# A change to a kernel

A Trainium2 kernel in raw Bass. Each change is traced through the code before it is run; then its result is given, and at the end why.

## The inputs

From the reference program:

~~~python
kernel_name = 'mk_flamingo_gated_d2_seqx_r8_35eef1'
~~~

The reference program's inputs, by name, type and shape:

~~~text
x: float32 [128, 64, 128]
ctx_1024: float32 [128, 64, 128]
g_xattn: float32 [2]
g_ffn: float32 [2]
L0_xattn_Wq: float32 [128, 128]
L0_xattn_bq: float32 [128]
L0_xattn_Wk: float32 [128, 128]
L0_xattn_bk: float32 [128]
L0_xattn_Wv: float32 [128, 128]
L0_xattn_bv: float32 [128]
L0_xattn_Wo: float32 [128, 128]
L0_xattn_bo: float32 [128]
L0_ffn_Wr: float32 [128, 8]
L0_ffn_br: float32 [8]
L0_ffn_W1: float32 [8, 128, 512]
L0_ffn_b1: float32 [8, 512]
L0_ffn_W2: float32 [8, 512, 128]
L0_ffn_b2: float32 [8, 128]
L0_ffn_gamma: float32 [128]
L0_ffn_beta: float32 [128]
L0_ffn_token_mask: int32 [4, 256]
L1_ffn_sim_matrix: float32 [128, 16]
L1_ffn_gates: float32 [16]
L1_ffn_q_proj: float32 [16, 128, 128]
L1_ffn_k_proj: float32 [16, 128, 128]
L1_ffn_v_proj: float32 [16, 128, 128]
L1_ffn_o_proj: float32 [16, 128, 128]
~~~

## The kernel

This version passes the check below. Parts that the changes do not touch are left out, as marked.

~~~python
from contextlib import ExitStack
import concourse.bass as bass
from concourse import mybir
ALU = mybir.AluOpType
ACT = mybir.ActivationFunctionType
F32 = mybir.dt.float32
BF16 = mybir.dt.bfloat16
I32 = mybir.dt.int32
U32 = mybir.dt.uint32
AX = mybir.AxisListType
P = 128
B, SEQ, DM = 128, 64, 128
N = B * SEQ
T = N // P
NH = 16
HD = DM // NH
SCALE = float(HD) ** -0.5
G = 4
E0, F0 = 8, 512
# ... lines 20 to 24 left out
EPS = 1e-5
BAND = 4
# ... lines 27 to 32 stand in the diff
C = 2
def build(nc, x, ctx_in, g_xattn, g_ffn, Wq, bq, Wk, bk, Wv, bv, Wo, bo, Wr, br, W1, b1, W2, b2,
          gamma, beta, token_mask, sim_matrix, gates, q_proj, k_proj, v_proj, o_proj, out):
    with ExitStack() as stack:
        def sb(name, shape, dt=F32):
            return stack.enter_context(nc.sbuf_tensor(name, shape, dt))
        def sem(name):
            return stack.enter_context(nc.semaphore(name))
        x_d = x.rearrange("b s d -> (b s) d").rearrange("(t p) d -> p t d", p=P)
        out_d = out.rearrange("b s d -> (b s) d").rearrange("(t p) d -> p t d", p=P)
# ... lines 43 to 50 left out
        before = sb("before", [P, P], BF16)
# ... lines 52 to 76 left out
        bv_sb = sb("bv_sb", [P, 2, DM])
        bo_sb = sb("bo_sb", [P, DM])
        br_sb = sb("br_sb", [P, E0])
# ... lines 80 to 82 left out
        tg = sb("tg", [P, 4])
        tgbo = sb("tgbo", [P, DM])
        xres = sb("xres", [P, T, DM])
        hres = sb("hres", [P, T, DM])
        stats = sb("stats", [P, 3, 6])
        mv = sb("mv", [P, 3, 2])
        veps = sb("veps", [P, 3])
        root = sb("root", [P, 3])
        squares = sb("squares", [P, 1])
        norm = sb("norm", [P, 1])
        xn = sb("xn", [P, DM])
# ... lines 94 to 98 left out
        vx = sb("vx", [P, 2, 2, G, 2, 2, W1COL])
        es = sb("es", [P, 2, G, 2, 2 * SEQ])
        mx = sb("mx", [P, NH])
        pT = sb("pT", [P, 2, G, P])
# ... lines 103 to 105 left out
        ytmp = sb("ytmp", [P, DM])
        hn = sb("hn", [P, DM])
        hT = sb("hT", [P, P])
        lg = sb("lg", [P, E0])
        mx8 = sb("mx8", [P, 8])
        ix8 = sb("ix8", [P, 8], U32)
        topv = sb("topv", [P, T, 2])
        topi = sb("topi", [P, T, 2])
# ... lines 114 to 170 left out
        rw = sb("rw", [P, T, E1])
# ... lines 172 to 188 left out
        result = sb("result", [P, 2, DM])
        psS = stack.enter_context(nc.psum_tensor("psS", [P, G, 512], F32))
        psT = stack.enter_context(nc.psum_tensor("psT", [P, 512], F32))
        psP = stack.enter_context(nc.psum_tensor("psP", [P, 512], F32))
        psR = stack.enter_context(nc.psum_tensor("psR", [P, 512], F32))
        psO = stack.enter_context(nc.psum_tensor("psO", [P, 512], F32))
        o_ps = psO[:, 0:NH * W1COL].rearrange("p (h w) -> p h w", w=W1COL)
        y_ps = psO[:, 272:400]
# ... lines 197 to 206 left out
        variances = sem("variances")
        roots = sem("roots")
        x_norm = sem("x_norm")
        xc_ps = sem("xc_ps")
        xc_sb = sem("xc_sb")
        proj = sem("proj")
        qx_w = sem("qx_w")
        kT_w = sem("kT_w")
        vx_w = sem("vx_w")
        scores = sem("scores")
        shifted = sem("shifted")
        probs = sem("probs")
        pT_ps = sem("pT_ps")
        pT_sb = sem("pT_sb")
        av = sem("av")
        o_norm = sem("o_norm")
        oT_p = sem("oT_p")
        oT_s = sem("oT_s")
        y_p = sem("y_p")
        y_s = sem("y_s")
        h_norm = sem("h_norm")
        h_kept = sem("h_kept")
        hT_p = sem("hT_p")
        hT_s = sem("hT_s")
        lg_p = sem("lg_p")
        lg_s = sem("lg_s")
        top = sem("top")
        top_kept = sem("top_kept")
# ... lines 235 to 263 left out
        rw_s = sem("rw_s")
        ewts = sem("ewts")
        xs_s = sem("xs_s")
        xsT_p = sem("xsT_p")
        xsT_s = sem("xsT_s")
        qkv_p = sem("qkv_p")
        qkv_s = sem("qkv_s")
# ... lines 271 to 279 left out
        ao_s = sem("ao_s")
        z_p = sem("z_p")
        z_s = sem("z_s")
        res_s = sem("res_s")
        res_out = [sem(f"res_out{j}") for j in range(2)]
# ... lines 285 to 290 left out
        def number(k, off):
            return off if k is None else k * 2 + off
        def tile(a, k, off):
            if k is None:
                return a[:, off]
            half = a[:, :, :].rearrange("p (k j) d -> p k j d", j=2)
            return half[:, bass.ds(k + off // 2, 1), off % 2, :].rearrange("p o d -> p (o d)")
# ... lines 298 to 303 stand in the diff
            hi -= (hi - lo + 1) % 2
            for s in range(first, lo):
                step(None, s)
            with engine.Fori(0, (hi - lo + 1) // 2) as k:
                for j in range(2):
                    step(k, lo + j)
            for s in range(hi + 1, last + 1):
                step(None, s)
# ... lines 312 to 323 left out
        def _(sp):
            for s in LOOPED:
                sp.sem_inc(s, C)
            for dst, src in LOADS:
                sp.dma_start(dst, src).then_inc(loads, 16)
# ... lines 329 to 358 left out
            with sp.Fori(0, E0 // 2) as k:
                for j in range(2):
                    sp.wait_ge(yrow_ps, k * (2 * XT) + C)
                    one = bass.ds(k, 1)
                    sp.dma_start(w1_sb[:, j, :], w1_d[one, j].rearrange("o c f -> (o c) f")).then_inc(w_in[j], 16)
                    sp.dma_start(w2_sb[:, j, :, :], w2_d[one, j].rearrange("o p f c -> (o p) f c")).then_inc(w_in[j], 16)
                    with nc.allow_non_contiguous_dma(reason="one bias per partition"):
                        sp.dma_start(b1_sb[:, j, :], b1_d[one, j].rearrange("o p f -> (o p) f")).then_inc(w_in[j], 16)
                    sp.dma_start(b2_sb[:, j, :], b2_d[one, j].rearrange("o q c -> (o q) c").broadcast_to([P, DM])).then_inc(w_in[j], 16)
                    for m in range(XT):
                        t = j * XT + m
                        if t >= 2:
                            sp.wait_ge(rT_ps, k * (2 * XT) + t - 1 + C)
                        else:
                            sp.wait_ge(rT_ps, k * (2 * XT) + C)
                        sp.dma_start(rows_in[:, t % 2, :, :], in_d[one, j, m].rearrange("o p r d -> (o p) r d")).then_inc(rows_in_s[t % 2], 16)
# ... lines 375 to 378 left out
            for s in rows_out_s:
                sp.wait_ge(s, 16 * XT * (E0 // 2) + C)
            def load_ctx2(k, off):
                i = number(k, off)
                after(sp, xc_ps, T + i - 1)
                sp.dma_start(ctok[:, off % 2, :], tile(ctx_d, k, off)).then_inc(ctx_s[off % 2], 16)
                after(sp, vx_w, 2 * T + i * 2 - 2)
                half = ctxdup_d.rearrange("s (k j) b d -> s k j b d", j=2)[:, :, off % 2]
# ... lines 387 to 399 stand in the diff
        def _(pool):
            steps = []
# ... lines 402 to 415 left out
            for h in range(2):
                rows = slice(h * SEQ, (h + 1) * SEQ)
# ... lines 418 to 424 left out
                           allow_small_or_imprecise_dtypes=True))
            make(pool.iota(caps[:, :], pattern=[[CAP, E0]], base=0, channel_multiplier=0,
# ... lines 427 to 444 stand in the diff
            with pool.Fori(0, T // RING) as k:
# ... lines 446 to 465 left out
            def step(k, off):
                n = number(k, off)
                after(pool, variances, T + 5 + n + 5)
                pool.tensor_tensor(root[:, :], veps[:, :], powr[:, 0:3], ALU.pow).then_inc(roots, 1)
                if k is not None or 0 <= off + 4 < T:
                    xt = tile(xres, k, off + 4)
                    after(pool, moe_n, n + 5)
                    pool.sem_inc(taken, 1)
                    pool.tensor_tensor(moen[:, :], moen[:, :], tggamma[:, :], ALU.mult)
                    pool.tensor_tensor(xt, xt, tgbeta[:, :], ALU.add).then_inc(x2_s, 1)
                    after(pool, x2_s, 2 * n + 9)
                    pool.sem_inc(taken, 1)
                    pool.tensor_tensor(xt, xt, moen[:, :], ALU.add).then_inc(x2_s, 1)
                if k is not None or 0 <= off < T:
                    after(pool, squares_s, n + 1)
                    after(pool, lg_s, T + n)
                    pool.tensor_tensor(norm[:, :], squares[:, :], powr[:, 0:1], ALU.pow).then_inc(norm_s, 1)
                    after(pool, h_norm, T + n + 1)
                    pool.sem_inc(taken, 1)
                    pool.tensor_copy(tile(hres, k, off), hn[:, :]).then_inc(h_kept, 1)
                if k is not None or 0 <= off + 6 < T:
                    fetch(k, off + 6)
# ... lines 488 to 492 left out
        def _(dve):
            dve.wait_ge(made, MADE)
            dve.wait_ge(loads, 16 * len(LOADS))
            dve.tensor_reduce(headmask4[:, :], ident[:, :].rearrange("p (g h d) -> p h g d", g=G, h=4),
                              AX.XY, ALU.add).then_inc(prep, 1)
            dve.wait_ge(prep, 1)
            for b in range(2):
                dve.tensor_copy(headmask[:, b, :, :], headmask4[:, :].unsqueeze(2).broadcast_to([P, 4, SEQ])).then_inc(prep, 1)
            dve.tensor_copy(ident_bf[:, :], ident[:, :]).then_inc(prep, 1)
            dve.tensor_copy(ones_bf[:, :], ones[:, :]).then_inc(prep, 1)
            dve.memset(vx[:, :, :, :, :, :, :], 0.0).then_inc(prep, 1)
            dve.wait_ge(prep, 6)
            for h in range(2):
                dve.memset(vx[h * SEQ:(h + 1) * SEQ, :, :, :, :, h, HD].rearrange("p u b g h -> p (u b g h)"), 1.0).then_inc(prep, 1)
            dve.wait_ge(tanhs, 1)
            dve.tensor_scalar(tgbo[:, :], bo_sb[:, :], tg[:, 0:1], None, ALU.mult).then_inc(prep, 1)
            dve.wait_ge(prep, 9)
            dve.tensor_copy(mx[:, 0:1], tg[:, 0:1]).then_inc(consts, 1)
            dve.memset(mv[:, :, :], 1.0)
# ... lines 512 to 522 stand in the diff
            def norm_heads():
                dve.reciprocal(rc[:, :], o_ps[:, :, HD])
                dve.drain()
                dve.tensor_tensor(osb[:, :, :], o_ps[:, :, 0:HD], rc[:, :].unsqueeze(2).broadcast_to([P, NH, HD]),
                                  ALU.mult).then_inc(o_norm, 1)
            def step(k, off):
                n = number(k, off)
# ... lines 530 to 536 stand in the diff
                    for b in range(2):
                        q = psP[:, b * SEQ:(b + 1) * SEQ].unsqueeze(1).broadcast_to([P, 4, SEQ])
# ... lines 539 to 598 stand in the diff
            dve.wait_ge(simprep, 3)
            dve.tensor_tensor(simn[:, :], sim_sb[:, :], simsq[:, :], ALU.mult)
            dve.wait_ge(tanhs, 2)
            dve.tensor_scalar(sig[:, :], sig[:, :], 1.0, None, ALU.add)
# ... lines 603 to 607 left out
            dve.wait_ge(top_kept, 2 * T + C)
            dve.tensor_tensor(dist[:, :], topv[:, :, 0], topv[:, :, 1], ALU.subtract).then_inc(routes_d, 1)
# ... lines 610 to 628 left out
            def count(op, against):
# ... lines 630 to 720 left out
            def add_bias(k, t):
# ... lines 722 to 724 left out
                dve.tensor_tensor(rows_out[:, t % 2, :, :], yb[t % 2][:, 0:2 * P].rearrange("p (r d) -> p r d", r=2),
                                  b2_sb[:, t // XT, :].unsqueeze(1).broadcast_to([P, 2, DM]), ALU.add).then_inc(yrow_sb, 1)
            with dve.Fori(0, E0 // 2) as k:
                for t in range(2 * XT):
# ... lines 729 to 736 left out
                        dve.wait_ge(w_in[t // XT], k * 64 + 64 + C)
# ... lines 738 to 744 stand in the diff
                if has(4):
                    gt = tile(gate, k, off + 4)
# ... lines 747 to 755 stand in the diff
                    after(dve, xc_ps, T + n + 3)
                    after(dve, scores, T + n + 2)
                    if has(3):
                        after(dve, x2_s, 2 * n + 8)
                    for b in range(2):
                        q = psP[:, b * SEQ:(b + 1) * SEQ].unsqueeze(1).broadcast_to([P, 4, SEQ])
                        dve.tensor_tensor(qx[:, b, :, :], q, headmask[:, b, :, :], ALU.mult).then_inc(qx_w, 1)
# ... lines 763 to 777 left out
                if has(-1):
                    dve.scalar_tensor_tensor(lgr[:, :], lg_ps, norm[:, 0:1], sig[:, :], ALU.mult, ALU.subtract).then_inc(lg_s, 1)
# ... lines 780 to 814 left out
                if has(4):
                    after(dve, x2_s, 2 * n + 8)
                    dve.tensor_scalar(moen[:, :], moe2[:, :], mv[:, 0, 0:1], root[:, 0:1], ALU.subtract, ALU.mult).then_inc(moe_n, 1)
                if has(0):
                    after(dve, hT_p, T + n)
                    after(dve, h_kept, T + n)
                    dve.tensor_scalar(hn[:, :], x3, mv[:, 2, 0:1], root[:, 2:3], ALU.subtract, ALU.mult).then_inc(h_norm, 1)
                if has(3):
                    after(dve, xc_ps, T + n + 3)
                    dve.tensor_scalar(xn[:, :], tile(xres, k, off + 3), mv[:, 1, 0:1], root[:, 1:2],
                                      ALU.subtract, ALU.mult).then_inc(x_norm, 1)
# ... lines 826 to 828 left out
                if has(0):
                    dve.tensor_tensor_reduce(hsq[:, :], hn[:, :], hn[:, :], 1.0, 1e-12, ALU.mult, ALU.add, squares[:, 0:1]).then_inc(squares_s, 1)
# ... lines 831 to 840 stand in the diff
                i = number(k, off)
                rwi = tile(rw, k, off)
                for c in range(4):
                    after(dve, z_p, i * 4 + c + 1)
                    dve.tensor_tensor(z[:, 4 * c:4 * c + 4, :], zb[c % 3][:, :].rearrange("p (e d) -> p e d", e=4),
                                      rwi[:, 4 * c:4 * c + 4].unsqueeze(2).broadcast_to([P, 4, DM]), ALU.mult).then_inc(z_s, 1)
                dve.drain()
                dve.tensor_reduce(zsum[:, :], z[:, :, :].rearrange("p e d -> p d e"), AX.X, ALU.add)
                dve.drain()
# ... lines 850 to 856 stand in the diff
                if has(-1):
                    after(dve, sc_p, n)
                    after(dve, pr_e, n - 1)
# ... lines 860 to 865 stand in the diff
                    after(dve, pr_e, n)
                    dve.reciprocal(screc[:, :], scsum[:, :])
                    dve.drain()
                    after(dve, prT_p, n - 1)
                    dve.tensor_scalar(prn[:, :], pr[:, :], screc[:, 0:1], None, ALU.mult).then_inc(pr_s, 1)
                if has(0):
                    after(dve, qkv_p, n + 1)
                    after(dve, ao_p, n - 1)
                    after(dve, qkT_p, n)
# ... lines 875 to 900 stand in the diff
                    after(act, oT_p, n)
                if has(-2):
                    after(act, hT_p, n - 1)
                if has(2):
                    after(act, proj, n + 2)
# ... lines 906 to 922 stand in the diff
                for t in range(2 * XT):
# ... lines 924 to 932 left out
                    for f in range(FB):
# ... lines 934 to 943 stand in the diff
                    after(act, hT_p, T + n)
                if has(2):
# ... lines 946 to 957 stand in the diff
                if has(2):
                    act.wait_ge(vdup_s[off % 2], (n + 2 - off % 2) * 16 + 32 + C)
                    after(act, av, T + n + 1)
                    for h in range(2):
                        rows = slice(h * SEQ, (h + 1) * SEQ)
# ... lines 963 to 974 stand in the diff
                if has(-1):
                    after(act, qkT_p, n)
                    act.copy(qkT[:, :], psT[:, 0:2 * P]).then_inc(qkT_s, 1)
                    after(act, sc_m, n)
                    after(act, pr_s, n - 1)
                    act.activation(pr[:, :], sc[:, :], ACT.Exp, bias=scmax[:, 0:1], accum_out=scsum[:, :]).then_inc(pr_e, 1)
                if has(1):
                    for c in range(2):
                        evacuate_shares(n + 1, (off + 1) % 2, c)
                if has(-1):
                    after(act, prT_p, n)
                    after(act, ao_p, n - 1)
                    act.copy(prT[:, :], psT[:, 3 * P:4 * P]).then_inc(prT_s, 1)
                if has(1):
                    evacuate_shares(n + 1, (off + 1) % 2, 2)
                if has(-1):
                    after(act, ao_p, n)
                    after(act, z_p, 4 * n - 4)
# ... lines 993 to 999 stand in the diff
            def score_products(start):
                for b in range(2):
                    for hj in range(2):
                        for g in range(G):
                            rows = slice(32 * g, 32 * g + 32)
                            m = pe.matmul(psS[:, g, (2 * b + hj) * SEQ:(2 * b + hj + 1) * SEQ],
# ... lines 1006 to 1014 stand in the diff
            def value_products(buffer):
                for b in range(2):
                    for g in range(G):
# ... lines 1018 to 1022 left out
                m.then_inc(av, 1)
            def step(k, off):
                n = number(k, off)
                def has(lag):
                    return k is not None or 0 <= off + lag < T
                if has(1):
                    after(pe, qx_w, 2 * n + 4)
# ... lines 1030 to 1035 stand in the diff
                if has(2):
                    after(pe, x_norm, n + 3)
                    pe.transpose(psT[:, 0:P], xn[:, :], ident[:, :])
                    pe.wait_ge(ctx_s[off % 2], (n + 2 - off % 2) * 8 + 16 + C)
                    pe.transpose(psT[:, P:2 * P], ctok[:, off % 2, :], ident[:, :]).then_inc(xc_ps, 1)
                if has(-1):
                    after(pe, o_norm, n)
                    pe.transpose(psT[:, 2 * P:3 * P], osb[:, :, :].rearrange("p h d -> p (h d)"), ident[:, :]).then_inc(oT_p, 1)
                if has(-2):
# ... lines 1045 to 1051 stand in the diff
                    after(pe, kT_w, n + 2)
                    after(pe, vx_w, 2 * n + 4)
                    pe.matmul(psP[:, 0:P], wq_sb[:, :], xT[:, :], start=True, stop=True)
                    pe.matmul(psP[:, P:2 * P], wk_sb[:, :], cT[:, :, 0, :], start=True, stop=True)
# ... lines 1056 to 1063 stand in the diff
                if has(-1):
                    after(pe, oT_s, n)
                    pe.matmul(y_ps, oT[:, :], wo_sb[:, :], start=True, stop=True).then_inc(y_p, 1)
                if has(-2):
                    after(pe, hT_s, n - 1)
                    pe.matmul(psO[:, 400:400 + E0], hT[:, :], wr_sb[:, :], start=True, stop=True).then_inc(lg_p, 1)
                if has(0):
# ... lines 1071 to 1077 stand in the diff
                pe.wait_ge(searched, n + 1 + C)
                pe.matmul(psP[:, 0:E0], ones_bf[:, :], counts[:, :], start=True, stop=True).then_inc(counted, 1)
            pe.wait_ge(searched, 33 + C)
            pe.matmul(psP[:, 0:E0], ones_bf[:, :], counts[:, :], start=True, stop=True).then_inc(counted, 1)
            for r in range(2):
# ... lines 1083 to 1085 left out
                pe.matmul(psR[:, :], ones_bf[:, :], f, start=True, stop=True).then_inc(counted, 1)
# ... lines 1087 to 1100 left out
            with pe.Fori(0, E0 // 2) as k:
                for t in range(2 * XT):
# ... lines 1103 to 1120 left out
                                      w1_sb[:, t // XT, f * P:(f + 1) * P], rowsT[:, t % 2, :], start=True, stop=True)
                    m.then_inc(hid_ps, 1)
# ... lines 1123 to 1132 stand in the diff
                    after(pe, shifted, T + n + 1)
# ... lines 1134 to 1139 stand in the diff
                    pe.wait_ge(ctx_s[off % 2], 8 * T + (n + 2 - off % 2) * 8 + 16 + C)
                    pe.transpose(psT[:, 0:P], ctok[:, off % 2, :], ident[:, :])
                    after(pe, x_norm, T + n + 3)
                    after(pe, qx_w, 2 * T + 2 * n + 4)
                    pe.transpose(psP[:, 0:P], xn[:, :], ident[:, :]).then_inc(xc_ps, 1)
                if has(-1):
# ... lines 1146 to 1153 stand in the diff
                    after(pe, hT_s, T + n)
                    pe.matmul(lg_ps, hT[:, :], simn[:, :], start=True, stop=True).then_inc(lg_p, 1)
                if has(0):
# ... lines 1157 to 1163 stand in the diff
                for e in range(4 * c, 4 * c + 4):
                    m = pe.transpose(psS[:, c % 2, (e % 4) * P:(e % 4 + 1) * P], xs[:, e, :], ident[:, :])
                m.then_inc(xsT_p, 1)
            def project(n, buffer, c):
                if c == 0:
                    after(pe, qkv_s, n - 1)
                after(pe, xsT_s, n * 4 + c + 1)
                for e in range(4 * c, 4 * c + 4):
                    m = pe.matmul(pq[buffer][:, 0:3 * DM], xsT[:, buffer, e, :], wqkv[:, e, :], start=(e == 0), stop=(e == E1 - 1))
                if c == 3:
                    m.then_inc(qkv_p, 1)
            def out_products(n, c):
                after(pe, ao_s, n + 1)
# ... lines 1177 to 1188 stand in the diff
                    after(pe, prT_s, n - 1)
                    pe.transpose(psT[:, 0:P], qkv[:, o, 0:P], ident[:, :])
                    pe.transpose(psT[:, P:2 * P], qkv[:, o, P:2 * P], ident[:, :]).then_inc(qkT_p, 1)
                if has(0):
                    project(n, b, 0)
                if has(-1):
                    after(pe, qkT_s, n)
# ... lines 1196 to 1201 stand in the diff
                if has(-1):
# ... lines 1203 to 1223 stand in the diff
        'L1_ffn_q_proj', 'L1_ffn_k_proj', 'L1_ffn_v_proj', 'L1_ffn_o_proj']
_OUTS = [((128, 64, 128), 'float32')]
# ... lines 1226 to 1243 left out
~~~

## The check

Each version is built for the chip and then run in the instruction-level simulator with its race detector on. The run must end, and the outputs must be finite and agree with the reference within bounds. A version can fail by a data race, a semaphore race, a deadlock, NaN or inf, wrong values, a read of memory that it has not written, or a refusal by the build. The simulator fills memory that was never written with NaN and refuses most reads of bytes that still belong to an earlier tile.

## Change 1, to the kernel above

~~~diff
--- before.py
+++ after.py
@@ -27,6 +27,7 @@
 NEG = -1.0e30
 LOWEST = -3.0e38
 SATURATED = 16.635532
+E_LAG = 2
 RING = 8
 SKIP = 1 << 20
 W1COL = HD + 1
@@ -298,6 +299,8 @@
         def after(engine, semaphore, count):
             if not isinstance(count, int) or count > 0:
                 engine.wait_ge(semaphore, count + C)
+        def upto(count, total):
+            return min(count, total) if isinstance(count, int) else count
         def run_steps(engine, first, last, before, behind, step):
             lo = -before
             hi = T - 1 - behind
@@ -387,13 +390,13 @@
                 src = half[:, off // 2] if k is None else half[:, bass.ds(k + off // 2, 1)].rearrange("s o b d -> s (o b) d")
                 for h in range(2):
                     sp.dma_start(vdup[h * SEQ:(h + 1) * SEQ, off % 2, :, :], src).then_inc(vdup_s[off % 2], 16)
-            with sp.Fori(0, T // 2) as k:
-                for j in range(2):
-                    load_ctx2(k, j)
-            with sp.Fori(0, T // 2) as k:
-                for j in range(2):
-                    after(sp, res_s, number(k, j) + 1)
-                    sp.dma_start(tile(out_d, k, j), result[:, j, :]).then_inc(res_out[j], 16)
+            def step(k, off):
+                if k is not None or 0 <= off + 3 < T:
+                    load_ctx2(k, off + 3)
+                if k is not None or 0 <= off - 4 < T:
+                    after(sp, res_s, number(k, off) - 3)
+                    sp.dma_start(tile(out_d, k, off - 4), result[:, off % 2, :]).then_inc(res_out[off % 2], 16)
+            run_steps(sp, -3, T + 3, -4, 3, step)
             for s in res_out:
                 sp.wait_ge(s, 16 * (T // 2) + C)
         @block.gpsimd
@@ -427,18 +430,18 @@
                            allow_small_or_imprecise_dtypes=True))
             def step(k, off):
                 n = number(k, off)
-                after(pool, variances, n + 4)
+                after(pool, variances, n + 3)
                 pool.tensor_tensor(root[:, 0:2], veps[:, 0:2], powr[:, 0:2], ALU.pow).then_inc(roots, 1)
-                if k is not None or 0 <= off - 1 < T:
-                    after(pool, h_norm, n)
+                if k is not None or 0 <= off - 3 < T:
+                    after(pool, top, 2 * n - 4)
                     pool.sem_inc(taken, 1)
-                    pool.tensor_copy(tile(hres, k, off - 1), hn[:, :]).then_inc(h_kept, 1)
+                    pool.tensor_copy(tile(topv, k, off - 3), mx8[:, 0:2]).then_inc(top_kept, 1)
+                    pool.tensor_copy(tile(topi, k, off - 3), ix8[:, 0:2]).then_inc(top_kept, 1)
                 if k is not None or 0 <= off - 2 < T:
-                    after(pool, top, 2 * n - 2)
+                    after(pool, h_norm, n - 1)
                     pool.sem_inc(taken, 1)
-                    pool.tensor_copy(tile(topv, k, off - 2), mx8[:, 0:2]).then_inc(top_kept, 1)
-                    pool.tensor_copy(tile(topi, k, off - 2), ix8[:, 0:2]).then_inc(top_kept, 1)
-            run_steps(pool, -3, T + 1, -2, 3, step)
+                    pool.tensor_copy(tile(hres, k, off - 2), hn[:, :]).then_inc(h_kept, 1)
+            run_steps(pool, -2, T + 2, -3, 2, step)
             pool.wait_ge(simprep, 2)
             pool.tensor_tensor(simsq[:, :], simsq[:, :], powr[:, 0:E1], ALU.pow).then_inc(simprep, 1)
             pool.wait_ge(zeroed, 16 * (ROWS // P // 16))
@@ -512,11 +515,11 @@
             dve.memset(veps[:, :], 1.0)
             dve.drain()
             s4 = psS[:, :, 0:2 * P].rearrange("p g (a k) -> p g a k", k=SEQ)
-            def shift_scores(done, i, buffer):
-                after(dve, scores, done + i + 1)
+            def maxima(i):
+                after(dve, scores, i + 1)
                 dve.tensor_reduce(mx[:, :].rearrange("p (g a) -> p g a", g=G), s4, AX.X, ALU.max)
-                dve.drain()
-                after(dve, pT_ps, 2 * (done + i) - 2)
+            def shift_scores(i, buffer):
+                after(dve, pT_ps, 2 * i - 2)
                 dve.tensor_tensor(es[:, buffer].rearrange("p g b (a k) -> p g (b a) k", k=SEQ), s4,
                                   mx[:, :].rearrange("p (g a) -> p g a", g=G).unsqueeze(3).broadcast_to([P, G, 4, SEQ]),
                                   ALU.subtract).then_inc(shifted, 1)
@@ -530,7 +533,62 @@
                 def has(lag):
                     return k is not None or 0 <= off + lag < T
                 if has(1):
-                    shift_scores(0, n + 1, (off + 1) % 2)
+                    after(dve, proj, n + 2)
+                    for h in range(2):
+                        rows = slice(h * SEQ, (h + 1) * SEQ)
+                        v = psP[rows, 2 * P:4 * P].rearrange("p (b g j h d) -> p (b g) j h d", b=2, g=G, j=2, h=2)[:, :, h, :, :]
+                        bvv = bv_sb[rows, :, :].rearrange("p b (g j h d) -> p (b g) j h d", g=G, j=2, h=2)[:, :, h, :, :]
+                        after(dve, av, n)
+                        dst = vx[rows, (off + 1) % 2, :, :, :, h, 0:HD].rearrange("p b g h d -> p (b g) h d")
+                        dve.tensor_tensor(dst, v, bvv, ALU.add).then_inc(vx_w, 1)
+                if has(-1):
+                    after(dve, av, n)
+                if has(-2):
+                    after(dve, y_p, n - 1)
+                if has(-3):
+                    after(dve, lg_p, n - 2)
+                if has(-1):
+                    after(dve, oT_p, n - 1)
+                    norm_heads()
+                if has(-2):
+                    dve.scalar_tensor_tensor(ytmp[:, :], y_ps, tg[:, 0:1], tgbo[:, :], ALU.mult, ALU.add).then_inc(y_s, 1)
+                if has(-3):
+                    after(dve, top_kept, 2 * n - 6)
+                    dve.tensor_tensor(lg[:, :], psO[:, 400:400 + E0], br_sb[:, :], ALU.add).then_inc(lg_s, 1)
+                dve.drain()
+                if has(-2):
+                    x1 = tile(xres, k, off - 2)
+                    dve.tensor_tensor(x1, x1, ytmp[:, :], ALU.add)
+                if has(2):
+                    dve.bn_stats(stats[:, 0, :], tile(xres, k, off + 2))
+                if has(-3):
+                    dve.max(mx8[:, :], lg[:, :]).then_inc(top, 1)
+                dve.drain()
+                if has(-2):
+                    dve.bn_stats(stats[:, 1, :], x1)
+                if has(2):
+                    dve.bn_aggr(mv[:, 0, :], stats[:, 0, :])
+                if has(-3):
+                    dve.max_index(ix8[:, :], mx8[:, :], lg[:, :]).then_inc(top, 1)
+                dve.drain()
+                if has(-2):
+                    dve.bn_aggr(mv[:, 1, :], stats[:, 1, :])
+                    dve.drain()
+                dve.tensor_scalar(veps[:, 0:2], mv[:, 0:2, 1], EPS, None, ALU.add).then_inc(variances, 1)
+                if has(1):
+                    maxima(n + 1)
+                after(dve, roots, n + 3)
+                if has(2):
+                    after(dve, xc_ps, n + 2)
+                    dve.tensor_scalar(xn[:, :], tile(xres, k, off + 2), mv[:, 0, 0:1], root[:, 0:1],
+                                      ALU.subtract, ALU.mult).then_inc(x_norm, 1)
+                if has(-2):
+                    after(dve, hT_p, n - 2)
+                    after(dve, h_kept, n - 2)
+                    dve.tensor_scalar(hn[:, :], x1, mv[:, 1, 0:1], root[:, 1:2], ALU.subtract, ALU.mult).then_inc(h_norm, 1)
+                dve.drain()
+                if has(1):
+                    shift_scores(n + 1, (off + 1) % 2)
                 if has(2):
                     after(dve, proj, n + 3)
                     after(dve, scores, n + 2)
@@ -539,60 +597,10 @@
                         dve.scalar_tensor_tensor(qx[:, b, :, :], q, bq_sb[:, 0:1], headmask[:, b, :, :],
                                                  ALU.add, ALU.mult).then_inc(qx_w, 1)
                     dve.tensor_scalar(kT[:, :], psP[:, P:2 * P], bk_sb[:, 0:1], None, ALU.add).then_inc(kT_w, 1)
-                if has(0):
-                    after(dve, av, n + 1)
-                if has(-1):
-                    after(dve, y_p, n)
-                if has(-2):
-                    after(dve, lg_p, n - 1)
-                if has(0):
-                    after(dve, oT_p, n)
-                    norm_heads()
-                if has(-1):
-                    dve.scalar_tensor_tensor(ytmp[:, :], y_ps, tg[:, 0:1], tgbo[:, :], ALU.mult, ALU.add).then_inc(y_s, 1)
-                if has(-2):
-                    after(dve, top_kept, 2 * n - 4)
-                    dve.tensor_tensor(lg[:, :], psO[:, 400:400 + E0], br_sb[:, :], ALU.add).then_inc(lg_s, 1)
-                if has(2):
-                    for h in range(2):
-                        rows = slice(h * SEQ, (h + 1) * SEQ)
-                        v = psP[rows, 2 * P:4 * P].rearrange("p (b g j h d) -> p (b g) j h d", b=2, g=G, j=2, h=2)[:, :, h, :, :]
-                        bvv = bv_sb[rows, :, :].rearrange("p b (g j h d) -> p (b g) j h d", g=G, j=2, h=2)[:, :, h, :, :]
-                        dst = vx[rows, off % 2, :, :, :, h, 0:HD].rearrange("p b g h d -> p (b g) h d")
-                        dve.tensor_tensor(dst, v, bvv, ALU.add).then_inc(vx_w, 1)
-                dve.drain()
-                if has(-1):
-                    x1 = tile(xres, k, off - 1)
-                    dve.tensor_tensor(x1, x1, ytmp[:, :], ALU.add)
-                if has(3):
-                    dve.bn_stats(stats[:, 0, :], tile(xres, k, off + 3))
-                if has(-2):
-                    dve.max(mx8[:, :], lg[:, :]).then_inc(top, 1)
-                dve.drain()
-                if has(-1):
-                    dve.bn_stats(stats[:, 1, :], x1)
-                if has(3):
-                    dve.bn_aggr(mv[:, 0, :], stats[:, 0, :])
-                if has(-2):
-                    dve.max_index(ix8[:, :], mx8[:, :], lg[:, :]).then_inc(top, 1)
-                dve.drain()
-                if has(-1):
-                    dve.bn_aggr(mv[:, 1, :], stats[:, 1, :])
-                    dve.drain()
-                dve.tensor_scalar(veps[:, 0:2], mv[:, 0:2, 1], EPS, None, ALU.add).then_inc(variances, 1)
-                after(dve, roots, n + 4)
-                if has(3):
-                    after(dve, xc_ps, n + 3)
-                    dve.tensor_scalar(xn[:, :], tile(xres, k, off + 3), mv[:, 0, 0:1], root[:, 0:1],
-                                      ALU.subtract, ALU.mult).then_inc(x_norm, 1)
-                if has(-1):
-                    after(dve, hT_p, n - 1)
-                    after(dve, h_kept, n - 1)
-                    dve.tensor_scalar(hn[:, :], x1, mv[:, 1, 0:1], root[:, 1:2], ALU.subtract, ALU.mult).then_inc(h_norm, 1)
-                if k is None and off == 0:
+                if k is None and off == 1:
                     dve.wait_ge(x_in, 32)
             dve.wait_ge(x_in, 16)
-            run_steps(dve, -3, T + 1, -2, 3, step)
+            run_steps(dve, -2, T + 2, -3, 2, step)
             dve.tensor_tensor(simsq[:, :], sim_sb[:, :], sim_sb[:, :], ALU.mult).then_inc(simprep, 1)
             dve.wait_ge(counted, 1 + C)
             dve.tensor_scalar(simsq[:, :], psT[:, 0:E1], 1e-12, None, ALU.add).then_inc(simprep, 1)
@@ -738,7 +746,7 @@
                     if t >= 1:
                         add_bias(k, t - 1)
                 add_bias(k, 2 * XT - 1)
-            def step(k, off):
+            def attend_band(k, off):
                 n = number(k, off)
                 def has(lag):
                     return k is not None or 0 <= off + lag < T
@@ -747,9 +755,10 @@
                     dve.wait_ge(fetched_s[off % 2], (n + 4 - off % 2) * 16 + 32)
                     dve.scalar_tensor_tensor(moe[:, :], fetched[:, off % 2, 0, :], gt[:, 0:1], tile(hres, k, off + 4), ALU.mult, ALU.add)
                 if has(1):
-                    shift_scores(T, n + 1, (off + 1) % 2)
-                else:
-                    dve.drain()
+                    maxima(T + n + 1)
+                dve.drain()
+                if has(1):
+                    shift_scores(T + n + 1, (off + 1) % 2)
                 if has(4):
                     dve.scalar_tensor_tensor(moe2[:, :], fetched[:, off % 2, 1, :], gt[:, 1:2], moe[:, :], ALU.mult, ALU.add).then_inc(merged, 1)
                 if has(2):
@@ -831,10 +840,10 @@
                 dve.drain()
                 if has(-1):
                     dve.tensor_scalar(tile(rw, k, off - 1), gpr[:, :], grec[:, 0:1], None, ALU.mult).then_inc(rw_s, 1)
-            run_steps(dve, -4, T + 1, -2, 6, step)
             def weigh(k, off):
                 i = number(k, off)
                 after(dve, xsT_p, i * 4)
+                after(dve, h_kept, T + i + 1)
                 dve.tensor_tensor(xs[:, :, :], tile(hres, k, off).unsqueeze(1).broadcast_to([P, E1, DM]),
                                   tile(rw, k, off).unsqueeze(2).broadcast_to([P, E1, DM]), ALU.mult).then_inc(xs_s, 1)
             def combine(k, off):
@@ -850,7 +859,7 @@
                 dve.wait_ge(res_out[off % 2], (i - off % 2) * 8 + C)
                 dve.scalar_tensor_tensor(result[:, off % 2, :], zsum[:, :], tg[:, 3:4], tile(xres, k, off),
                                          ALU.mult, ALU.add).then_inc(res_s, 1)
-            def step(k, off):
+            def attend_experts(k, off):
                 n = number(k, off)
                 def has(lag):
                     return k is not None or 0 <= off + lag < T
@@ -860,6 +869,8 @@
                     dve.scalar_tensor_tensor(sc[:, :], psT[:, 2 * P:3 * P], float(DM) ** -0.5, causal[:, :], ALU.mult, ALU.add)
                     dve.drain()
                     dve.tensor_reduce(scmax[:, :], sc[:, :], AX.X, ALU.max, negate=True).then_inc(sc_m, 1)
+                else:
+                    dve.drain()
                 if has(1):
                     weigh(k, off + 1)
                 if has(-1):
@@ -875,26 +886,32 @@
                     dve.tensor_copy(qkv[:, off % 2, :], pq[off % 2][:, 0:3 * DM]).then_inc(qkv_s, 1)
                 if has(-1):
                     combine(k, off - 1)
-            run_steps(dve, -1, T + 1, -2, 1, step)
+            def step(k, off):
+                if k is not None or off <= T + 1:
+                    attend_band(k, off)
+                if k is not None or off >= 1:
+                    attend_experts(k, off - E_LAG)
+            run_steps(dve, -4, T + 3, -3, 6, step)
         @block.scalar
         def _(act):
             act.wait_ge(loads, 16 * len(LOADS))
             act.activation(tg[:, :], g_sb[:, :], ACT.Tanh).then_inc(tanhs, 1)
             act.activation(sig[:, :], sig[:, :], ACT.Exp, scale=-1.0).then_inc(tanhs, 1)
             act.wait_ge(consts, 1)
-            def evacuate_probs(done, i):
-                for b in range(2):
-                    after(act, pT_ps, 2 * (done + i) + b + 1)
-                    after(act, av, done + i)
-                    act.copy(pT[:, b].rearrange("p g k -> p (g k)"), psR[:, :]).then_inc(pT_sb, 1)
-            def exponentials(done, i, buffer):
-                after(act, shifted, done + i + 1)
+            def evacuate_probs(i, b):
+                after(act, pT_ps, 2 * i + b + 1)
+                after(act, av, i)
+                act.copy(pT[:, b].rearrange("p g k -> p (g k)"), psR[:, :]).then_inc(pT_sb, 1)
+            def exponentials(i, buffer):
+                after(act, shifted, i + 1)
                 e = es[:, buffer].rearrange("p g b k -> p (g b k)")
                 act.activation(e, e, ACT.Exp, scale=SCALE).then_inc(probs, 1)
             def step(k, off):
                 n = number(k, off)
                 def has(lag):
                     return k is not None or 0 <= off + lag < T
+                if has(0):
+                    evacuate_probs(n, 0)
                 if has(2):
                     after(act, xc_ps, n + 3)
                 if has(-1):
@@ -906,17 +923,17 @@
                     act.copy(xT[:, :], psT[:, 0:P]).then_inc(xc_sb, 1)
                     act.copy(cT[:, :, :, :], psT[:, P:2 * P].rearrange("p (b k) -> p b k", b=2).unsqueeze(2)
                              .broadcast_to([P, 2, 2, SEQ])).then_inc(xc_sb, 1)
-                if has(0):
-                    evacuate_probs(0, n)
                 if has(-1):
                     after(act, y_p, n - 1)
                     act.copy(oT[:, :], psT[:, 2 * P:3 * P]).then_inc(oT_s, 1)
                 if has(-2):
                     after(act, lg_p, n - 2)
                     act.copy(hT[:, :], psT[:, 3 * P:4 * P]).then_inc(hT_s, 1)
-                if has(1):
-                    exponentials(0, n + 1, (off + 1) % 2)
-            run_steps(act, -3, T + 1, -2, 3, step)
+                if has(0):
+                    evacuate_probs(n, 1)
+                if has(1):
+                    exponentials(n + 1, (off + 1) % 2)
+            run_steps(act, -2, T + 1, -2, 3, step)
             act.wait_ge(routes_d, 1)
             act.activation(gexp[:, 1, :], dist[:, :], ACT.Exp, scale=-1.0).then_inc(gexp_s, 1)
             with act.Fori(0, E0 // 2) as k:
@@ -934,10 +951,12 @@
                         m = act.activation(hidT[:, t % 2, f, :], psS[:, 2 * (t % 2) + f // 2, (f % 2) * 256:(f % 2) * 256 + 256],
                                            ACT.Gelu, bias=b1_sb[:, j, f:f + 1])
                     m.then_inc(hid_sb, 1)
-            def step(k, off):
+            def attend_band(k, off):
                 n = number(k, off)
                 def has(lag):
                     return k is not None or 0 <= off + lag < T
+                if has(0):
+                    evacuate_probs(T + n, 0)
                 if has(2):
                     after(act, xc_ps, T + n + 3)
                 if has(-1):
@@ -946,12 +965,12 @@
                     after(act, scores, T + n + 2)
                     act.copy(kT[:, :], psT[:, 0:P]).then_inc(kT_w, 1)
                 if has(0):
-                    evacuate_probs(T, n)
+                    evacuate_probs(T + n, 1)
                 if has(-1):
                     after(act, lg_p, T + n - 1)
                     act.copy(hT[:, :], psT[:, 3 * P:4 * P]).then_inc(hT_s, 1)
                 if has(1):
-                    exponentials(T, n + 1, (off + 1) % 2)
+                    exponentials(T + n + 1, (off + 1) % 2)
                 if has(-1):
                     after(act, g_in, n)
                     act.activation(gex[:, :], relu[:, :], ACT.Exp, bias=nomax[:, 0:1]).then_inc(g_ex, 1)
@@ -963,12 +982,11 @@
                         v = vdup[rows, off % 2, :, :].rearrange("p b (g j h d) -> p (b g) j h d", g=G, j=2, h=2)[:, :, h, :, :]
                         dst = vx[rows, off % 2, :, :, :, h, 0:HD].rearrange("p b g h d -> p (b g) h d")
                         act.copy(dst, v).then_inc(vx_w, 1)
-            run_steps(act, -4, T + 1, -2, 6, step)
             def evacuate_shares(n, buffer, c):
                 after(act, xsT_p, n * 4 + c + 1)
                 after(act, qkv_p, n - 1)
                 act.copy(xsT[:, buffer, 4 * c:4 * c + 4, :].rearrange("p e t -> p (e t)"), psS[:, c % 2, :]).then_inc(xsT_s, 1)
-            def step(k, off):
+            def attend_experts(k, off):
                 n = number(k, off)
                 def has(lag):
                     return k is not None or 0 <= off + lag < T
@@ -993,7 +1011,12 @@
                     act.copy(aoT[:, :], psT[:, 0:P]).then_inc(ao_s, 1)
                 if has(1):
                     evacuate_shares(n + 1, (off + 1) % 2, 3)
-            run_steps(act, -1, T + 1, -2, 1, step)
+            def step(k, off):
+                if k is not None or off <= T + 1:
+                    attend_band(k, off)
+                if k is not None or off >= 1:
+                    attend_experts(k, off - E_LAG)
+            run_steps(act, -4, T + 3, -3, 6, step)
         @block.tensor
         def _(pe):
             pe.wait_ge(consts, 1)
@@ -1006,9 +1029,9 @@
                                           qx[rows, b, 2 * hj:2 * hj + 2, :], kT[rows, b * SEQ:(b + 1) * SEQ],
                                           start=start, stop=True, skip_group_check=not start)
                 m.then_inc(scores, 1)
-            def turn_probs(done, i, buffer, b):
-                after(pe, probs, done + i + 1)
-                after(pe, pT_sb, 2 * (done + i) + b)
+            def turn_probs(i, buffer, b):
+                after(pe, probs, i + 1)
+                after(pe, pT_sb, 2 * i + b)
                 for g in range(G):
                     m = pe.transpose(psR[:, g * P:(g + 1) * P], es[:, buffer, g, b, :], ident[:, :])
                 m.then_inc(pT_ps, 1)
@@ -1030,6 +1053,8 @@
                     after(pe, kT_w, n + 2)
                     after(pe, shifted, n + 1)
                     score_products(True)
+                if has(0):
+                    turn_probs(n, off % 2, 0)
                 after(pe, xc_sb, min(2 * T, 2 * n + 4) if k is None else 2 * n + 4)
                 after(pe, oT_s, n - 1)
                 after(pe, hT_s, n - 2)
@@ -1045,7 +1070,7 @@
                     after(pe, h_norm, n - 1)
                     pe.transpose(psT[:, 3 * P:4 * P], hn[:, :], ident[:, :]).then_inc(hT_p, 1)
                 if has(0):
-                    turn_probs(0, n, off % 2, 0)
+                    turn_probs(n, off % 2, 1)
                 if has(2):
                     after(pe, xc_sb, 2 * n + 6)
                     after(pe, qx_w, 2 * n + 4)
@@ -1056,8 +1081,6 @@
                     for b in range(2):
                         m = pe.matmul(psP[:, (2 + b) * P:(3 + b) * P], cT[:, b, :, :], wv_sb[:, :], start=True, stop=True)
                     m.then_inc(proj, 1)
-                if has(0):
-                    turn_probs(0, n, off % 2, 1)
                 after(pe, o_norm, min(T, n) if k is None else n)
                 after(pe, y_s, n - 1)
                 after(pe, lg_s, n - 2)
@@ -1071,7 +1094,7 @@
                     after(pe, pT_sb, 2 * n + 2)
                     after(pe, vx_w, 2 * n + 2)
                     value_products(off % 2)
-            run_steps(pe, -3, T + 1, -2, 3, step)
+            run_steps(pe, -2, T + 1, -2, 3, step)
             pe.wait_ge(simprep, 1)
             pe.matmul(psT[:, 0:E1], ones[:, :], simsq[:, :], start=True, stop=True).then_inc(counted, 1)
             with pe.Fori(0, 32) as n:
@@ -1123,10 +1146,12 @@
                     if t >= 1:
                         expert_out_rows(k, t - 1)
                 expert_out_rows(k, 2 * XT - 1)
-            def step(k, off):
+            def attend_band(k, off):
                 n = number(k, off)
                 def has(lag):
                     return k is not None or 0 <= off + lag < T
+                after(pe, xsT_s, upto(4 * n - 4, 4 * T))
+                after(pe, qkv_s, upto(n - 2, T))
                 if has(1):
                     after(pe, qx_w, 2 * T + 2 * n + 4)
                     after(pe, kT_w, T + n + 2)
@@ -1134,6 +1159,10 @@
                     for g in range(G):
                         pe.matmul(psS[:, g, 0:2 * P], ident_bf[:, :], band4[:, :, :], start=True, stop=True, skip_group_check=True)
                     score_products(False)
+                after(pe, z_s, upto(4 * n - 12, 4 * T))
+                after(pe, ao_s, upto(n - 3, T))
+                if has(0):
+                    turn_probs(T + n, off % 2, 0)
                 after(pe, kT_w, min(2 * T, T + n + 2) if k is None else T + n + 2)
                 after(pe, hT_s, T + n - 1)
                 if has(2):
@@ -1146,8 +1175,7 @@
                     after(pe, h_norm, T + n)
                     pe.transpose(psT[:, 3 * P:4 * P], hn[:, :], ident[:, :]).then_inc(hT_p, 1)
                 if has(0):
-                    turn_probs(T, n, off % 2, 0)
-                    turn_probs(T, n, off % 2, 1)
+                    turn_probs(T + n, off % 2, 1)
                 after(pe, o_norm, min(2 * T, T + n) if k is None else T + n)
                 after(pe, lg_s, T + n - 1)
                 if has(-1):
@@ -1157,7 +1185,6 @@
                     after(pe, pT_sb, 2 * T + 2 * n + 2)
                     after(pe, vx_w, 2 * T + 2 * n + 2)
                     value_products(off % 2)
-            run_steps(pe, -4, T + 1, -2, 6, step)
             def turn_shares(n, c):
                 after(pe, xs_s, n + 1)
                 after(pe, xsT_s, n * 4 + c - 1)
@@ -1177,12 +1204,16 @@
                 if c % 3 == 0:
                     after(pe, z_s, n * 4 + c // 3)
                 pe.matmul(zb[c % 3][:, :], aoT[:, :], wo1[:, 4 * c:4 * c + 4, :], start=True, stop=True).then_inc(z_p, 1)
-            def step(k, off):
+            def attend_experts(k, off):
                 n = number(k, off)
                 b = off % 2
                 o = 1 - b
+                d = n + E_LAG
                 def has(lag):
                     return k is not None or 0 <= off + lag < T
+                after(pe, shifted, upto(T + d + 2, 2 * T))
+                after(pe, kT_w, upto(T + d + 3, 2 * T))
+                after(pe, hT_s, upto(T + d, 2 * T))
                 if has(-1):
                     after(pe, qkv_s, n)
                     after(pe, ao_s, n - 1)
@@ -1196,6 +1227,7 @@
                     pe.matmul(psT[:, 2 * P:3 * P], qkT[:, 0:P], qkT[:, P:2 * P], start=True, stop=True).then_inc(sc_p, 1)
                 if has(0):
                     project(n, b, 1)
+                    project(n, b, 2)
                 if has(1):
                     turn_shares(n + 1, 0)
                     turn_shares(n + 1, 1)
@@ -1203,21 +1235,28 @@
                     after(pe, pr_s, n)
                     pe.transpose(psT[:, 3 * P:4 * P], prn[:, :], ident[:, :]).then_inc(prT_p, 1)
                 if has(0):
-                    project(n, b, 2)
+                    project(n, b, 3)
                 if has(1):
                     turn_shares(n + 1, 2)
                 if has(-1):
                     after(pe, prT_s, n)
                     pe.matmul(psT[:, 0:P], qkv[:, o, 2 * P:3 * P], prT[:, :], start=True, stop=True).then_inc(ao_p, 1)
-                if has(0):
-                    project(n, b, 3)
                 if has(1):
                     turn_shares(n + 1, 3)
+                after(pe, qx_w, upto(2 * T + 2 * d + 6, 4 * T))
+                after(pe, pT_sb, upto(2 * T + 2 * d + 2, 4 * T))
+                after(pe, o_norm, upto(T + d + 1, 2 * T))
+                after(pe, lg_s, upto(T + d, 2 * T))
                 if has(-1):
                     for c in range(4):
                         out_products(n - 1, c)
             pe.wait_ge(ewts, 64)
-            run_steps(pe, -1, T + 1, -2, 1, step)
+            def step(k, off):
+                if k is not None or off <= T + 1:
+                    attend_band(k, off)
+                if k is not None or off >= 1:
+                    attend_experts(k, off - E_LAG)
+            run_steps(pe, -4, T + 3, -3, 6, step)
 _INS = ['x', 'ctx_1024', 'g_xattn', 'g_ffn', 'L0_xattn_Wq', 'L0_xattn_bq', 'L0_xattn_Wk', 'L0_xattn_bk', 'L0_xattn_Wv',
         'L0_xattn_bv', 'L0_xattn_Wo', 'L0_xattn_bo', 'L0_ffn_Wr', 'L0_ffn_br', 'L0_ffn_W1', 'L0_ffn_b1', 'L0_ffn_W2',
         'L0_ffn_b2', 'L0_ffn_gamma', 'L0_ffn_beta', 'L0_ffn_token_mask', 'L1_ffn_sim_matrix', 'L1_ffn_gates',
~~~

### Trace

1. Hunks in order.
- Constants: `E_LAG = 2`. Helper `upto` caps an integer count.
- sp: the context loads and the output stores merge into one stepped loop (`ctok`, `vdup`, `result`, `res_s`, `res_out`).
- pool, phase 1: lags shift (`variances`, `top`, `h_norm`; `topv`, `topi`, `hres`).
- DVE, phase 1: `maxima` is split from `shift_scores`, every later lag moves by one, and the V bias add moves to the next step's head (psP, psO, psS, `vx`, `es`, `mx`).
- DVE, phase 2: band and expert steps merge, `weigh` gains an `h_kept` wait, and a drain is added.
- ACT: `evacuate_probs` is split per half, and phase 2 is merged.
- PE: `turn_probs` is reordered, phase 2 is merged, and cross waits cover psS, psT, psP, psR, psO.

2. Loop ranges, T = 64. sp has lo=4 and hi=60, trimmed to 59: static -3..3, loop 4..59, static 60..67. Loads cover tiles 0..63, and stores (off-4) cover 0..63. In the loop off is 4 or 5, so the load's off+3 is 7 or 8 and `k + off // 2` gives tile 2k+7 or 2k+8. Store indices are 2k and 2k+1. Phase-1 pool and DVE: static -2..2, loop 3..60, static 61..66. Phase 2 on DVE, ACT and PE: static -4..2, loop 3..56, static 57..67. The expert offset in the loop is 1 or 2, and `off - 1` is 0 or 1. No index goes negative.

3. sp: can a store starve a load? Step o loads tile o+3, then waits `res_s` o-3. PE at step s needs context tile s+2, loaded at o=s-1, behind the store at o=s-2 of tile s-6. DVE combines tile s-3 in step s, so tile s-6 belongs to step s-3. The chain points backwards and cannot cycle. `result` uses `off % 2`, the parity of off-4.

4. Phase-1 counts. DVE increments `variances` once per step from -2, so step n gives n+3, which pool waits for; `roots` n+3 follows. The steps -2..66 give 69 = T+5, the base of phase 2's `T + 5 + n + 5`. `top`: tile n-3 makes the count 2n-4, as pool waits. `h_norm`: tile n-2 gives n-1. Overwrites: `hn` of tile n-2 waits `h_kept` n-2, and `mx8` of n-3 waits `top_kept` 2n-6. Each covers the previous tile.

5. psP in phase 1: DVE now reads V of tile n+1 at the head of step n. Can PE overwrite it? PE's projection of tile n+2 in step n waits `after(pe, vx_w, 2 * n + 4)`, which is two increments for each tile through n+1. DVE's wait `proj` n+2 is met by PE step n-1. No cycle. The `vx` buffer (n+1)%2 was last read for tile n-1, and `after(dve, av, n)` covers that.

6. psO: DVE step n reads o of tile n-1, y of n-2 and logits of n-3 after `av` n, `y_p` n-1, `lg_p` n-2, all from PE step n-1. PE's own writes in step n wait `o_norm` n, `y_s` n-1, `lg_s` n-2, the results of exactly those reads. At n=65 the cap gives 64, 64, 63. DVE's step 66 takes the last logits.

7. DVE hazards within phase 1. The Trainium skill says a DVE read after write without a wait can be stale. `maxima` writes `mx`, and the drain after `hn` stands before `shift_scores`. `lg` to `max` to `max_index`, `ytmp` to `x1` to `bn_stats`, and `mv` to `veps` each have a drain between. `es` buffer (n+1)%2 waits `pT_ps` 2n, which covers tile n-1. The x wait moves to off 1; tile 3 is normalised there and tile 4 at step 2, the same border as before.

8. psR and ACT order. PE step n: scores of n+1, `turn_probs(n,0)` (`probs` n+1 from ACT step n-1), psT transposes, `turn_probs(n,1)` needing `pT_sb` 2n+1. ACT: half 0 evacuated first, then psT copies, then half 1, then exponentials of n+1. ACT's psT waits need PE transposes fed by DVE's `xn` and `hn`, which need only `scores` n+2, already issued. PE's projection needs `xc_sb` 2n+6, which ACT makes before half 1. No loop of waits.

9. Phase 2 bank sharing. `pq` and `zb` are bound in left-out lines; the bank names cannot be read. The printed waits fit `pq` in psS and `zb` over psP, psR, psO, without proving it. `turn_shares` visibly writes `psS[:, c % 2]`.

10. Band scores at step s against expert psS use at step s-1 (m = s-3): shares of tile s-2 give `xsT_s` 4s-4, and qkv of tile s-3 gives `qkv_s` s-2. The lines wait `4 * n - 4` and `n - 2`: exact. Trip s=2 waits 4 for tile 0 shared at s=1; s=30 waits 116 and 28.

11. The other banks: out products of step s-1 are tile s-4, `z_s` 4s-12, `ao_s` s-3; both match the printed waits ahead of `turn_probs`. psT's expert readers finish before `ao_s`, since ao depends on prT, which depends on the DVE read of `sc`.

12. Reverse direction, experts at step s with d = s. `shifted` T+s+2 is tile s+1; `kT_w` T+s+3 is tile s+2; `hT_s` T+s is tile s-1: all the band's readers of psS and psT at step s. Before out products: `qx_w` 2T+2s+6 (tile s+2), `pT_sb` 2T+2s+2 (tile s), `o_norm` T+s+1 and `lg_s` T+s. The part of `norm_heads` is not printed, but `h_norm` for tile n at step n fits. At s=67 the caps give 2T and 4T, reached at the ends.

13. Deadlock inside a merged step? PE experts wait for DVE and ACT band work of step s, which on both precedes experts and depends on PE's band of step s, already issued. Within experts: `sc`, then `weigh` and exp, then turns 0 and 1, prT, project 3, turn 2, ao, turn 3, out. Turn 2 needs ACT evacuation 0, turn 3 evacuation 1. ACT's order is exp, shares 0 and 1, prT, share 2, ao, share 3. It matches.

14. `weigh` of tile s-1 reads `rw`, written at the end of the same DVE band step; the drain before it is on both arms, the `else` added. It reads `hres` of s-1, pool's copy: `h_kept` T+i+1 = T+s, made at pool step s-1. `project(n, b, 2)` moved earlier reads `xsT` that band's `xsT_s` wait already covered.

15. `pe.wait_ge(ewts, 64)` now precedes the band too. Who issues those loads is left out; a DMA issued only after the band would hang. sp shows no room after the band loop. An alias of expert buffers with band buffers is likewise unseen.

16. Weighing: every printed count matches its producer and no cycle appears. The riskiest access is the band's score write into psS over shares and qkv, closed by `after(pe, xsT_s, upto(4 * n - 4, 4 * T))` and the `qkv_s` line after it. Residual risk sits in the unseen bindings, first a data race on a bank, then a hang at `ewts`. A pass is expected.

Verdict before the run: it passes the check (chance of passing: 80 in 100).

### Result

The version passed the check.

## Why change 1 passed

A near version failed with a data race:

~~~text
RaceCondition: Single-core race (core 0)
READ(rw) without proper synchronization with prior op WRITE(rw) which is DVE instruction #1947, but this READ is only synchronized with DVE instructions through #1946.
Prior Instruction I-2130 : DVE TensorScalarPtr out=[dt.float32@rw_set:[[1024, 128], [1, 16]]] in=[dt.float32@gpr_set:[[16, 128], [1, 16]], dt.float32@grec_set:[[1, 128], [1, 1]]] op0=AluOpType.mult reverse0=False op1=AluOpType.bypass reverse1=False apply_transpose=False is_tensor_scalar_addr=False is_scalar_tensor_tensor=False is_tensor_tensor_scan=False negate_second_output=False  update:S[rw_s]++1
[cut]
~~~

From that version to this one:

~~~diff
--- before.py
+++ after.py
@@ -870,4 +870,6 @@
                     dve.drain()
                     dve.tensor_reduce(scmax[:, :], sc[:, :], AX.X, ALU.max, negate=True).then_inc(sc_m, 1)
+                else:
+                    dve.drain()
                 if has(1):
                     weigh(k, off + 1)
~~~

The tightest new spot is `rw`. The merged DVE `step` ends `attend_band` with `dve.tensor_scalar(tile(rw, k, off - 1), ...)`, tile s-1. It then calls `attend_experts(k, off - E_LAG)`, whose `weigh(k, off + 1)` reads tile s-1 again: write and read in one step, on one queue.

From s=3 on, the expert branch `has(-1)` puts a `dve.drain()` between them. At s=1 and s=2 the expert offset is -1 and 0, so `has(-1)` is false while `has(1)` is true. There `else: dve.drain()` is the only fence. The waits on `xsT_p` and `h_kept` do not order it: `h_kept` T+s traces back to the `hn` of step s-1, and `xsT_p` to the `weigh` of step s-1 (at s=1 its count is 0, so there is no wait).

The near version lacks just that arm. Its message names `WRITE(rw)` as DVE instruction #1947 and the READ as synchronized only through #1946, the instruction just before the write. The printed part names no reader; `weigh` at s=1 is likely.

The rule comes from the message and the Trainium skill's Vector engine page: queue order does not make a DVE read after write safe without a wait. In the earlier kernel `run_steps` finished the whole band loop before the expert loop, so later band drains separated the two.

On a chip. No chip run of this version is shown, and a pass in the simulator leaves that open.

The trace in hindsight. The forecast was right. Step 14 decided it: "the drain before it is on both arms, the else added" is the line the near version lacks, though the weighing ranked the psS score write as riskier.

Step 8 is false in saying `xn` and `hn` "need only `scores` n+2": the printed DVE step also waits `proj` n+2, `roots` n+3, `xc_ps` n+2 and `h_kept` n-2 ahead of them. Those come from earlier steps or from pool, so no cycle follows. Step 1 overstates when it says that every later lag moves by one: the `qx` and `kT` block of DVE's phase 1 stays at `has(2)`.

Steps 9, 12 and 15 rested on left-out lines (the `pq` and `zb` bindings, the call of `norm_heads` in phase 2, the issuer of `ewts`). The pass settles those for the simulator only.

To carry over. When two loops on one DVE queue are merged so that a producer's last write meets a consumer's read in the same step, check the edge trips where a conditional branch that holds the only drain between them is skipped.
